# A change to a kernel

A Trainium2 kernel in raw Bass. Each change is traced through the code before it is run; then its result is given, and at the end why.

## The inputs

From the reference program:

~~~python
kernel_name = 'mk_perceiver_d2_seqx_r4_be68a6'
~~~

The reference program's inputs, by name, type and shape:

~~~text
x: float32 [16, 64, 256]
ctx_1024: float32 [16, 1601, 256]
mask_BxS2_bf0: bool [16, 1601]
L0_xattn_Wq: float32 [256, 256]
L0_xattn_bq: float32 [256]
L0_xattn_Wk: float32 [256, 256]
L0_xattn_bk: float32 [256]
L0_xattn_Wv: float32 [256, 256]
L0_xattn_bv: float32 [256]
L0_xattn_Wo: float32 [256, 256]
L0_xattn_bo: float32 [256]
L0_xattn_rel_k: float32 [5, 16]
L0_xattn_rel_v: float32 [5, 16]
L0_attn_W_q: float32 [256, 256]
L0_attn_W_dkv: float32 [256, 64]
L0_attn_W_uk: float32 [64, 256]
L0_attn_W_uv: float32 [64, 256]
L0_attn_W_o: float32 [256, 256]
L0_attn_ln_gamma: float32 [64]
L0_attn_ln_beta: float32 [64]
L0_ffn_router_w: float32 [8, 256]
L0_ffn_router_b: float32 [8]
L0_ffn_w_up: float32 [8, 512, 256]
L0_ffn_w_down: float32 [8, 256, 512]
L0_ffn_shared_w_up: float32 [1, 512, 256]
L0_ffn_shared_w_down: float32 [1, 256, 512]
L1_xattn_Wq: float32 [256, 256]
L1_xattn_bq: float32 [256]
L1_xattn_Wkv: float32 [256, 512]
L1_xattn_bkv: float32 [512]
L1_xattn_Wout: float32 [256, 256]
L1_xattn_bout: float32 [256]
L1_attn_norm_in_w: float32 [256]
L1_attn_conv_w: float32 [256, 1, 4]
L1_attn_conv_b: float32 [256]
L1_attn_q_w: float32 [256, 1024]
L1_attn_k_w: float32 [256, 1024]
L1_attn_v_w: float32 [256, 1024]
L1_attn_out_w: float32 [1024, 256]
L1_attn_alpha_w: float32 [256, 1024]
L1_attn_alpha_b: float32 [1024]
L1_attn_beta_w: float32 [256, 16]
L1_attn_beta_b: float32 [16]
L1_attn_head_norm_w: float32 [16, 64]
L1_attn_u1_w: float32 [256, 64]
L1_attn_u1_b: float32 [64]
L1_attn_u2_w: float32 [64, 256]
L1_attn_u2_b: float32 [256]
L1_attn_ff_norm_w: float32 [256]
L1_attn_ff_w1: float32 [256, 1024]
L1_attn_ff_w3: float32 [256, 1024]
L1_attn_ff_w2: float32 [1024, 256]
L1_ffn_w_gate: float32 [704, 256]
L1_ffn_w_up: float32 [704, 256]
L1_ffn_w_down: float32 [256, 704]
~~~

## The kernel

This version passes the check below. Parts that the changes do not touch are left out, as marked.

~~~python
import numpy as np
import concourse.bass as bass
from concourse import mybir
from contextlib import ExitStack
F32 = mybir.dt.float32
BF16 = mybir.dt.bfloat16
U8 = mybir.dt.uint8
ALU = mybir.AluOpType
ACT = mybir.ActivationFunctionType
AXX = mybir.AxisListType.X
B, S, D = 16, 64, 256
S2 = 1601
H, HD = 16, 16
NT = B * S // 128
KC = D // 128
NCH = -(-S2 // 128)
CHK = [min(128, S2 - 128 * c) for c in range(NCH)]
# ... lines 18 to 20 left out
RT = 4
RR = 128 // RT
HPT = RR // HD
# ... lines 24 to 27 left out
class Bank:
    def __init__(self, base=(0, 0, 0), stride=(0, 0, 0), step=0):
        self.base, self.stride, self.step = base, stride, step
# ... lines 31 to 34 left out
    def value(self, bank, local):
        return self.base[bank] + self.stride[bank] * self.step + local
def loop(nc, eng, count):
    return nc.Fori(0, count, engines=bass.OrderedEngineSet([eng.engine]), hint_back_edge=True)
class Persistent:
    def __init__(self, nc, ctx, c):
        def sb(name, shape, dt=F32):
            return ctx.enter_context(nc.sbuf_tensor(name, shape, dt))
# ... lines 43 to 46 left out
        self.ident = sb("ident", [128, 128])
# ... lines 48 to 51 left out
        self.PS = ctx.enter_context(nc.psum_tensor("banks", [128, 8, 512], F32))
        self.P = [self.PS[:, i, :] for i in range(8)]
# ... lines 54 to 56 left out
def ln_vector(dve, g, n):
# ... lines 58 to 64 left out
    dve.tensor_scalar(g.rs[:, :], g.mv[:, :, 1], 1e-5, None, ALU.add).then_inc(s["ve"], 1)
# ... lines 66 to 68 left out
    for t in range(NT):
        dve.tensor_scalar(g.XN[:, t, :], g.X[:, t, :], g.mv[:, t, 0:1], g.rs[:, t:t + 1],
                          ALU.subtract, ALU.mult).then_inc(s["xn"], 1)
def ln_most_moments(dve, g, n, m):
# ... lines 73 to 79 left out
    dve.tensor_scalar(g.rs[:, 0:NT - 1], g.mv[:, 0:NT - 1, 1], 1e-5, None, ALU.add).then_inc(s["most_ve"], 1)
# ... lines 81 to 84 left out
def ln_most_vector(dve, g, m):
# ... lines 86 to 89 left out
    for t in range(NT - 1):
        dve.tensor_scalar(g.XN[:, t, :], g.X[:, t, :], g.mv[:, t, 0:1], g.rs[:, t:t + 1],
                          ALU.subtract, ALU.mult).then_inc(s["xn"], 1)
def ln_last_vector(dve, g, n):
# ... lines 94 to 98 left out
    dve.tensor_scalar(g.rs[:, t:t + 1], g.mv[:, t, 1:2], 1e-5, None, ALU.add).then_inc(s["ve"], 1)
# ... lines 100 to 102 left out
    dve.tensor_scalar(g.XN[:, t, :], g.X[:, t, :], g.mv[:, t, 0:1], g.rs[:, t:t + 1],
                      ALU.subtract, ALU.mult).then_inc(s["xn"], 1)
# ... lines 105 to 121 left out
def ln_tensor(pe, g, n):
    s = g.sems
    for k in range(NT // 2):
        pe.wait_ge(s["xn"], NT * n + 2 * k + 2)
        for c in range(KC):
            for t in (2 * k, 2 * k + 1):
                last = pe.transpose(g.P[k][:, 256 * c + 128 * (t % 2):256 * c + 128 * (t % 2) + 128],
                                    g.XN[:, t, 128 * c:128 * c + 128], g.ident[:, :])
# ... lines 130 to 138 left out
def cross_attention(nc, g, n, m, ctx_t, w, coming, x=None, rel=None, mask=None):
    tag = f"x{n}_"
    with nc.cleanup_on_exit(), ExitStack() as ctx:
        def sb(name, shape, dt=F32):
            return ctx.enter_context(nc.sbuf_tensor(tag + name, shape, dt))
        def sem(name):
            return nc.alloc_semaphore(tag + name)
# ... lines 146 to 161 left out
        kT = sb("kT", [128, 2, 2, S2])
# ... lines 163 to 167 left out
        nm = sb("nm", [128, RT, RR])
# ... lines 169 to 207 left out
        max_full, max_read, nm_done, mb_done = sem("max_full"), sem("max_read"), sem("nm_done"), sem("mb_done")
        s_full, exp_done, av_done = sem("s_full"), sem("exp_done"), sem("av_done")
# ... lines 210 to 265 left out
        def _(sp):
            sp.dma_start(wk[:, :, :, :], w["wk"]).then_inc(wk_in, 16)
            sp.dma_start(bk[:, :], w["bk"]).then_inc(wk_in, 16)
            for k in range(NKB):
                sp.dma_start(cT[:, 0, :, KB0[k]:KB0[k] + KBS[k]], ctx_t[0, :, :, KB0[k]:KB0[k] + KBS[k]]).then_inc(ctx_in[0][k], 16)
                if k == 0 and x is not None:
                    sp.dma_start(g.X[:, :, :], x).then_inc(g.sems["x_in"], 16)
                    sp.dma_start(g.ident[:, :], g.c["ident"]).then_inc(g.sems["x_in"], 16)
# ... lines 274 to 292 left out
            with sp.Fori(0, B // 2 - 1) as i:
                for p in (0, 1):
                    for k in range(NKB):
                        sp.wait_ge(s_full, (2 * i + p) * NCH + -(-(KB0[k] + KBS[k]) // 128))
# ... lines 297 to 302 left out
        def _(pool):
# ... lines 304 to 307 left out
            def scores_table(b, p):
                if later(b):
                    pool.wait_ge(s_full, NCH * (b - 1) + 1)
# ... lines 311 to 314 left out
            def keys(bank, plan, p):
                for k in range(NKB):
# ... lines 317 to 319 left out
                    pool.tensor_copy(kbf[:, :, KB0[k]:KB0[k] + KBS[k]], kT[:, 1 - p, :, KB0[k]:KB0[k] + KBS[k]])\
# ... lines 321 to 364 left out
        def _(act):
            def key_block(bank, plan, p, k):
                for gg in range(2):
                    pb, use = plan.K[k][gg]
                    act.wait_ge(full[pb], bank.value(pb, use))
                    act.activation(kT[:, 1 - p, gg, KB0[k]:KB0[k] + KBS[k]], PJ[pb][:, 0:KBS[k]],
                                   ACT.Identity, bias=bk[:, gg:gg + 1]).then_inc(free[pb], 1)
# ... lines 372 to 377 left out
            for u in range(4):
                t, gg = divmod(u, 2)
                act.wait_ge(q_full, u + 1)
                act.activation(qT[:, gg, 512 * t:512 * t + 512], g.P[u][:, :], ACT.Identity,
                               bias=bq[:, gg:gg + 1]).then_inc(q_out, 1)
            def body(bank, plan, i, p, flags):
                ahead, attend, tail = flags
                b = 2 * i + p
                if ahead:
                    for k in range(0 if b == 0 else 1, NKB) if attend else ():
                        key_block(bank, plan, p, k)
                    if mask:
# ... lines 390 to 393 left out
                        act.activation(mb[:, None, :], mrow8[:, None, bass.ds(S2 * (b + 1), S2)], ACT.Copy, scale=mfirst[:, :])\
                           .then_inc(mb_done, 1)
                if attend:
                    if mask:
                        act.wait_ge(kbs_done, b + 1)
                    for c in range(NCH):
# ... lines 400 to 407 left out
                        act.wait_ge(s_full, NCH * b + c + 1)
                        bias = kbs[0:CHK[c], p, c:c + 1] if mask else 0.0
                        act.activation(PT[0:CHK[c], slot, :].rearrange("p (r x) -> p r x", r=RT),
                                       g.PS[0:CHK[c], 1:1 + RT, 0:WS], ACT.Exp,
                                       scale=HD ** -0.5, bias=bias).then_inc(exp_done, 1)
                    follows = next_keys(b)
                    if follows:
                        act.wait_ge(s_full, NCH * (b + 1))
# ... lines 416 to 430 left out
        def _(dve):
# ... lines 432 to 435 left out
            dve.memset(nm[:, :, :], 0.0).then_inc(set_v, 1)
            if rel:
                dve.tensor_scalar(bv[:, :], bv[:, :], rv4[:, :], None, ALU.add).then_inc(bvx_done, 1)
                dve.wait_ge(bvx_done, 1)
            dve.tensor_copy(bvx[:, :, :], bv[:, :, None].to_broadcast([128, 4, 128])).then_inc(bvx_done, 1)
            if rel:
                dve.tensor_copy(rmaskb[:, :, :], rmask[:, :, :]).then_inc(set_v, 1)
                dve.tensor_tensor(rdk[:, :], relk[:, 0:RD], relk[:, RD:RD + 1].to_broadcast([128, RD]), ALU.subtract)\
                   .then_inc(tab_done, 1)
                dve.tensor_tensor(rdv[:, :, :], relv[:, 0:RD, :], relv[:, RD:RD + 1, :].to_broadcast([128, RD, 32]),
                                  ALU.subtract).then_inc(set_v, 1)
# ... lines 447 to 455 left out
            def body(bank, plan, i, p, flags):
# ... lines 457 to 460 left out
                if ahead:
                    if later(b):
                        dve.wait_ge(s_full, NCH * b)
# ... lines 464 to 475 left out
                    if rel:
# ... lines 477 to 484 left out
                        dve.reduce_sum(Ds[:, :, :], Dj[:, :, :, :], AXX).then_inc(ds_done, 1)
# ... lines 486 to 491 left out
                def add_output():
# ... lines 493 to 496 left out
                    dve.tensor_tensor(x, x, OT[:, None, 4 * S:4 * S + D], ALU.add).then_inc(wo_read, 1)
                def maximum(u):
# ... lines 499 to 501 left out
                    dve.reduce_max(mx[:, H0[k]:H0[k] + 3:2, kb], g.PS[:, first:first + 2, 0:KBS[kb]], AXX).then_inc(max_read, 1)
# ... lines 503 to 511 left out
                def values(c):
# ... lines 513 to 517 left out
                    dve.tensor_copy(V[0:CHK[c], c % 6:c % 6 + n2, :, 0:HD],
# ... lines 519 to 533 left out
                if ahead:
# ... lines 535 to 540 left out
                    dve.tensor_reduce(nm[:, :, 0:NPR], mx[:, :, :].rearrange("p (r j) k -> p r j k", r=RT), AXX, ALU.max,
                                      negate=True).then_inc(nm_done, 1)
                    if not attend:
                        dve.wait_ge(bias_full, 1)
                        dve.tensor_tensor(bo[:, :], bo[:, :], OT[:, 0:D], ALU.add).then_inc(bias_out, 1)
                        dve.wait_ge(bias_out, 1)
                        dve.wait_ge(g.sems["xn"], NT * (n + 1))
                        dve.tensor_tensor(g.X[:, :, :], g.X[:, :, :], bo[:, None, :].to_broadcast([128, NT, D]), ALU.add)\
# ... lines 549 to 557 left out
        def _(pe):
# ... lines 559 to 595 left out
            def body(bank, plan, i, p, flags):
# ... lines 597 to 665 left out
                def scores(c):
# ... lines 667 to 672 left out
                    for gg in (0, 1):
                        for r in range(RT):
                            last = pe.matmul(SC[r][0:CHK[c], HPT * S * gg:HPT * S * gg + HPT * S],
                                             kT[rows(r), p, gg, 128 * c:128 * c + CHK[c]],
# ... lines 677 to 683 left out
                    last.then_inc(s_full, 1)
# ... lines 685 to 704 left out
                if attend:
                    pe.wait_ge(nm_done, b + 1)
                    pb = take(bank, plan.NM)
                    for r in range(RT):
                        last = pe.matmul(PJ[pb][rows(r), 0:128], nm[:, r, :], g.ident[:, :], start=True, stop=True)
# ... lines 710 to 748 left out
                for u in range(UN) if ahead and not attend else ():
                    maximum(u)
                    if u % 2:
                        k, gg = divmod(u // 2, 2)
                        key_block(Bank(SECT[1][2]), SECT[1][1][0], 0, 0, k, (gg,))
                if tail and not attend:
                    denominators()
                    output()
            run(pe, body)
            ln_tensor(pe, g, n + 1)
LAT = 64
HR = HD // 2
def latent_weights(nc, ctx, g, n, w):
    tag = f"l{n}_"
    def sb(name, shape, dt=F32):
        return ctx.enter_context(nc.sbuf_tensor(tag + name, shape, dt))
    wq, wo = sb("wq", [128, KC, D]), sb("wo", [128, 2, D])
    wd = sb("wd", [128, KC, LAT])
    wuk, wuv = sb("wuk", [128, D]), sb("wuv", [128, 2, D // 2])
    gam, bet = sb("gam", [128, LAT]), sb("bet", [128, LAT])
    cos, sin = sb("cos", [128, HR]), sb("sin", [128, HR])
    hmt = sb("hmt", [128, 2])
    causal = sb("causal", [128, S])
    wd_in, w_in = (ctx.enter_context(nc.semaphore(tag + k)) for k in ("wd_in", "w_in"))
    loads = [(wd[:, :, :], w["W_dkv"], wd_in)]
    for dst, src in ((wq[:, :, :], w["W_q"]), (gam[:, :], w["gamma"]), (bet[:, :], w["beta"]),
                     (wuk[0:LAT, :], w["W_uk"]), (wuv[LAT:128, :, :], w["W_uv"]), (cos[:, :], g.c["cos"]),
                     (sin[:, :], g.c["sin"]), (hmt[:, :], g.c["hmt"]), (causal[:, :], g.c["causal"]),
                     (wo[:, :, :], w["W_o"])):
        loads.append((dst, src, w_in))
    return (wq, wo, wd, wuk, wuv, gam, bet, cos, sin, hmt, causal, wd_in, w_in), loads
def latent_attention(nc, g, n, weights):
    tag = f"l{n}_"
    with nc.cleanup_on_exit(), ExitStack() as ctx:
        def sb(name, shape, dt=F32):
            return ctx.enter_context(nc.sbuf_tensor(tag + name, shape, dt))
        def sem(name):
            return nc.alloc_semaphore(tag + name)
        wq, wo, wd, wuk, wuv, gam, bet, cos, sin, hmt, causal, wd_in, w_in = weights
        qn, qr = sb("qn", [128, NT, D]), sb("qr", [128, NT, D])
        kn, kr = sb("kn", [128, NT, D]), sb("kr", [128, NT, D])
        ra, rb, rc, rd = (sb(k, [128, NT * H // 2, HR]) for k in ("ra", "rb", "rc", "rd"))
        lat, lat2 = sb("lat", [128, NT, LAT]), sb("lat2", [128, NT, 2, LAT])
        latT = sb("latT", [128, B * S])
        st, mv = sb("st", [128, NT, 6]), sb("mv", [128, NT, 2])
        ve, sd, rs = sb("ve", [128, NT]), sb("sd", [128, NT]), sb("rs", [128, NT])
        qb = sb("qb", [128, KC, B, 2 * S])
        kT = sb("kT", [128, KC, B * S])
# ... lines 797 to 802 stand in the diff
        bn, ve_done, sd_done, rs_done, ln = sem("bn"), sem("ve_done"), sem("sd_done"), sem("rs_done"), sem("ln")
        lt_full, lt_out, k_full, k_out, v_full, v_out, v_zero = (
# ... lines 805 to 812 stand in the diff
        HT = NT // 2
        TORDER = (("q", 0), ("q", 1), ("k", 0), ("k", 1), ("q", 2), ("q", 3), ("k", 2), ("k", 3))
        def rotate(eng, s, half, x, out, a, b):
            xv = x[:, HT * half:HT * half + HT, :].rearrange("p t (h d) -> p (t h) d", d=HD)
            ov = out[:, HT * half:HT * half + HT, :].rearrange("p t (h d) -> p (t h) d", d=HD)
            cb = cos[:, None, :].to_broadcast([128, HT * H, HR])
            sb_ = sin[:, None, :].to_broadcast([128, HT * H, HR])
            for k, (t1, t2, op) in enumerate(((cb, sb_, ALU.subtract), (sb_, cb, ALU.add))):
                if half or k:
                    eng.wait_ge(s, 6 * half + 3 * k)
                eng.tensor_tensor(a[:, :, :], xv[:, :, 0:HR], t1, ALU.mult).then_inc(s, 1)
                eng.tensor_tensor(b[:, :, :], xv[:, :, HR:HD], t2, ALU.mult).then_inc(s, 1)
                eng.wait_ge(s, 6 * half + 3 * k + 2)
                eng.tensor_tensor(ov[:, :, HR * k:HR * k + HR], a[:, :, :], b[:, :, :], op).then_inc(s, 1)
        block = ctx.enter_context(nc.Block())
        @block.gpsimd
        def _(pool):
            pool.wait_ge(g.sems["xn"], NT * (n + 1))
            pool.memset(V[0:64, :, :, 1, :], 0.0).then_inc(v_zero, 1)
            pool.wait_ge(v_zero, 1)
            pool.memset(V[64:128, :, :, 0, :], 0.0).then_inc(v_zero, 1)
            pool.wait_ge(v_zero, 2)
            pool.wait_ge(w_in, 16 * NL)
            pool.wait_ge(ln, NT + 2)
            for half in (0, 1):
                pool.wait_ge(q_out, 2 * half + 2)
                rotate(pool, rq, half, qn, qr, ra, rb)
        @block.scalar
        def _(act):
            act.wait_ge(ve_done, 1)
            act.activation(sd[:, :], ve[:, :], ACT.Sqrt).then_inc(sd_done, 1)
            for k in range(NT // 2):
                act.wait_ge(q_full, k + 1)
                act.activation(qn[:, 2 * k:2 * k + 2, :], g.P[k][:, :].rearrange("p (t n) -> p t n", t=2), ACT.Copy)\
                   .then_inc(q_out, 1)
            for k in range(2):
                act.wait_ge(lt_full, k + 1)
                act.activation(latT[:, 512 * k:512 * k + 512], g.P[5 + k][:, :], ACT.Copy).then_inc(lt_out, 1)
            for k in range(B // 4):
                act.wait_ge(v_full, k + 1)
                for o in (0, 1):
                    act.activation(V[64 * o:64 * o + 64, 4 * k:4 * k + 4, :, o, :],
                                   g.P[4 + k][64 * o:64 * o + 64, :].rearrange("p (b k d) -> p b k d", b=4, d=HD),
                                   ACT.Copy).then_inc(v_out, 1)
            act.wait_ge(w_in, 16 * NL)
            for j, (kind, k) in enumerate(TORDER):
                src = g.P[j][:, :].rearrange("p (c n) -> p c n", c=KC)
                if kind == "q":
                    act.wait_ge(t_full, j + 1)
                    for y in (0, 1):
                        act.activation(qb[:, :, 4 * k:4 * k + 4, S * y:S * y + S], src.rearrange("p c (b q) -> p c b q", q=S),
                                       ACT.Copy, scale=hmt[:, y:y + 1]).then_inc(t_out, 1)
                elif k < 2:
# ... lines 866 to 873 stand in the diff
                act.wait_ge(tr_full, b + 1)
                if b >= 1:
                    act.wait_ge(av_full, b)
                act.activation(PT[:, :, :, :], g.P[4].rearrange("p (a e q) -> p a e q", a=4, e=2), ACT.Copy).then_inc(pt_out, 1)
                if b + 2 < B:
                    exponentials(b + 2)
                act.wait_ge(av_full, b + 1)
                if b >= 2 and b % 2 == 0:
                    act.wait_ge(wo_full, b // 2)
                act.activation(oT[:, :, b % 2, :], g.P[5][:, 0:2 * S].rearrange("p (j q) -> p j q", j=2), ACT.Copy)\
# ... lines 884 to 889 stand in the diff
            dve.wait_ge(bn, NT)
            for t in range(NT):
                dve.bn_aggr(mv[:, t, :], st[:, t, :]).then_inc(bn, 1)
            dve.wait_ge(bn, 2 * NT)
            dve.tensor_scalar(ve[:, :], mv[:, :, 1], 1e-5, None, ALU.add).then_inc(ve_done, 1)
            dve.wait_ge(sd_done, 1)
            dve.reciprocal(rs[:, :], sd[:, :]).then_inc(rs_done, 1)
            dve.wait_ge(rs_done, 1)
            for t in range(NT):
# ... lines 899 to 904 stand in the diff
            dve.tensor_tensor(lat2[:, :, :, :], lat[:, :, None, :].to_broadcast([128, NT, 2, LAT]),
                              bet[:, None, None, :].to_broadcast([128, NT, 2, LAT]), ALU.add).then_inc(ln, 1)
            for half in (0, 1):
                for k in (2 * half, 2 * half + 1):
                    dve.wait_ge(k_full, k + 1)
                    dve.tensor_copy(kn[:, 2 * k:2 * k + 2, :], g.P[k][:, :].rearrange("p (t n) -> p t n", t=2)).then_inc(k_out, 1)
                dve.wait_ge(k_out, 2 * half + 2)
                rotate(dve, rk, half, kn, kr, rc, rd)
            for j, (kind, k) in enumerate(TORDER):
                if kind == "k" and k >= 2:
                    dve.wait_ge(t_full, j + 1)
                    dve.tensor_copy(kT[:, :, 256 * k:256 * k + 256],
                                    g.P[j][:, :].rearrange("p (c n) -> p c n", c=KC)).then_inc(kt_out, 1)
            steps = 0
            def done(ins):
                nonlocal steps
# ... lines 921 to 942 stand in the diff
                done(dve.reciprocal(rden[:, :], den[:, :]))
                dve.tensor_tensor(x, x, rden[:, :, None].to_broadcast([128, 8, S]), ALU.mult).then_inc(pn_done, 1)
            def add_output(i):
# ... lines 946 to 957 stand in the diff
        @block.tensor
        def _(pe):
            pe.wait_ge(wd_in, 16)
            xnt_ready(pe, g, n)
            for t in range(NT):
                for c in range(KC):
                    last = pe.matmul(g.P[4][:, LAT * t:LAT * t + LAT], g.XNT[:, c, 128 * t:128 * t + 128], wd[:, c, :],
                                     start=c == 0, stop=c == KC - 1)
            last.then_inc(lat_full, 1)
            pe.wait_ge(w_in, 16 * NL)
            for t in range(NT):
                for c in range(KC):
                    last = pe.matmul(g.P[t // 2][:, D * (t % 2):D * (t % 2) + D], g.XNT[:, c, 128 * t:128 * t + 128], wq[:, c, :],
                                     start=c == 0, stop=c == KC - 1)
                if t % 2:
                    last.then_inc(q_full, 1)
            pe.wait_ge(ln, NT + 2)
            for k in range(2):
                for t in range(4):
                    last = pe.transpose(g.P[5 + k][:, 128 * t:128 * t + 128],
                                        lat2[:, 4 * k + t, :, :].rearrange("p o d -> p (o d)"), g.ident[:, :])
                last.then_inc(lt_full, 1)
            for k in range(NT // 2):
                pe.wait_ge(q_out, k + 1)
                if k % 2 == 0:
                    pe.wait_ge(lt_out, k // 2 + 1)
                for t in (0, 1):
                    last_k = pe.matmul(g.P[k][:, D * t:D * t + D], latT[0:LAT, 128 * (2 * k + t):128 * (2 * k + t) + 128],
                                       wuk[0:LAT, :], start=True, stop=True)
                    if t:
                        last_k.then_inc(k_full, 1)
                    for b in (2 * t, 2 * t + 1):
                        for o in (0, 1):
                            last = pe.matmul(g.P[4 + k][64 * o:64 * o + 64, 128 * b:128 * b + 128],
                                             latT[LAT:128, S * (4 * k + b):S * (4 * k + b) + S], wuv[LAT:128, o, :],
                                             start=True, stop=True)
                last.then_inc(v_full, 1)
            for j, (kind, k) in enumerate(TORDER):
                src = qr if kind == "q" else kr
                pe.wait_ge(rq if kind == "q" else rk, 6 * (k // 2 + 1))
                if j < 4:
                    pe.wait_ge(k_out, j + 1)
                else:
                    pe.wait_ge(v_out, 2 * (j - 4) + 2)
                for c in range(KC):
                    for t in (0, 1):
                        last = pe.transpose(g.P[j][:, 256 * c + 128 * t:256 * c + 128 * t + 128],
                                            src[:, 2 * k + t, 128 * c:128 * c + 128], g.ident[:, :])
                last.then_inc(t_full, 1)
# ... lines 1007 to 1018 stand in the diff
                if i >= 1:
                    pe.wait_ge(x_done, i)
                for j in range(2):
# ... lines 1022 to 1027 stand in the diff
                pe.wait_ge(pn_done, b + 1)
                if b >= 1:
                    pe.wait_ge(pt_out, b)
                for a in range(4):
                    last = pe.transpose(g.P[4][:, 128 * a:128 * a + 128],
                                        sc[:, b % 3, 2 * a:2 * a + 2, :].rearrange("p h k -> p (h k)"), g.ident[:, :])
                last.then_inc(tr_full, 1)
                if b >= 2 and b % 2 == 0:
                    output(b // 2 - 1)
                if b + 3 < B:
                    scores(b + 3)
                pe.wait_ge(pt_out, b + 1)
                if b == 0:
                    pe.wait_ge(v_out, B // 2)
                    pe.wait_ge(v_zero, 2)
                else:
                    pe.wait_ge(ot_out, b)
                for k in range(8):
                    r, j = 32 * (k % 4), k // 4
                    last = pe.matmul(g.P[5][r:r + 32, S * j:S * j + S], V[:, b, k, :, :].rearrange("p o d -> p (o d)"),
                                     PT[:, k // 2, k % 2, :], start=True, stop=True)
                last.then_inc(av_full, 1)
            output(B // 2 - 1)
NR = 8
FC = F_MOE // 128
def moe(nc, g, n, w):
    tag = f"e{n}_"
    with nc.cleanup_on_exit(), ExitStack() as ctx:
        def sb(name, shape, dt=F32):
            return ctx.enter_context(nc.sbuf_tensor(tag + name, shape, dt))
        def sem(name):
            return nc.alloc_semaphore(tag + name)
        wu, wd = sb("wu", [128, 2, KC, F_MOE]), sb("wd", [128, 2, FC, D])
        wr, br = sb("wr", [128, KC, NR]), sb("br", [128, NR])
        tri = sb("tri", [128, NR, NR])
        pr = sb("pr", [128, NT, NR])
        m, den = sb("m", [128, NT]), sb("den", [128, NT])
        gt, eq = sb("gt", [128, NT, NR, NR]), sb("eq", [128, NT, NR, NR])
        rank, picked = sb("rank", [128, NT, NR]), sb("picked", [128, NT, NR])
        comb = sb("comb", [128, NT, E_MOE])
        hT = sb("hT", [128, 2, FC, 512])
        w_in, wu_in, wd_in = sem("w_in"), [sem("wu_in0"), sem("wu_in1")], [sem("wd_in0"), sem("wd_in1")]
        r_full, st, ex_done = sem("r_full"), sem("st"), sem("ex_done")
        up_full, h_out, dn_full, acc = sem("up_full"), sem("h_out"), sem("dn_full"), sem("acc")
        def run(eng, body):
            body(0, 0, True)
            body(0, 1, False)
            with loop(nc, eng, NR // 2 - 1) as i:
                body(i + 1, 0, False)
# ... lines 1077 to 1095 left out
        def _(act):
            ln_scalar(act, g, n)
            act.wait_ge(st, 2)
            act.activation(pr[:, :, :], pr[:, :, :], ACT.Exp).then_inc(ex_done, 1)
# ... lines 1100 to 1109 left out
        def _(dve):
# ... lines 1111 to 1113 left out
            dve.tensor_tensor(pr[:, :, :], g.P[0][:, 0:NT * NR].rearrange("p (t e) -> p t e", t=NT),
                              br[:, None, :].to_broadcast([128, NT, NR]), ALU.add).then_inc(st, 1)
            dve.wait_ge(st, 1)
            dve.reduce_max(m[:, :], pr[:, :, :], AXX).then_inc(acc, 1)
            dve.wait_ge(acc, 1)
            dve.tensor_tensor(pr[:, :, :], pr[:, :, :], m[:, :, None].to_broadcast([128, NT, NR]), ALU.subtract).then_inc(st, 1)
# ... lines 1120 to 1127 left out
            dve.wait_ge(ex_done, 1)
            after(dve.reduce_sum(den[:, :], pr[:, :, :], AXX))
# ... lines 1130 to 1134 left out
            after(dve.tensor_tensor(gt[:, :, :, :], gt[:, :, :, :], eq[:, :, :, :], ALU.add))
            after(dve.reduce_sum(rank[:, :, :], gt[:, :, :, :], AXX))
            after(dve.scalar_tensor_tensor(picked[:, :, :], rank[:, :, :], 1.5, pr[:, :, :], ALU.is_lt, ALU.mult))
            after(dve.reduce_sum(den[:, :], picked[:, :, :], AXX))
# ... lines 1139 to 1141 left out
            def body(i, q, first):
                e = 2 * i + q
                for t in range(NT):
# ... lines 1145 to 1147 left out
                    dve.scalar_tensor_tensor(g.X[:, t, :], g.P[4 + t % 4][:, 0:D], comb[:, t, bass.ds(e, 1)], g.X[:, t, :],
                                             ALU.mult, ALU.add).then_inc(acc, 1)
# ... lines 1150 to 1206 left out
        self.sem, self.names, self.at = sem, list(names), 0
# ... lines 1208 to 1211 left out
        self.at = (self.at + 1) % len(self.names)
        ins.then_inc(self.sem, 1)
def delta_weights(nc, ctx, g, n, w):
    tag = f"d{n}_"
    def sb(name, shape, dt=F32):
        return ctx.enter_context(nc.sbuf_tensor(tag + name, shape, dt))
# ... lines 1218 to 1224 left out
def delta_rule(nc, g, n, w, weights):
    tag = f"d{n}_"
    with nc.cleanup_on_exit(), ExitStack() as ctx:
        def sb(name, shape, dt=F32):
            return ctx.enter_context(nc.sbuf_tensor(tag + name, shape, dt))
        def sem(name):
            return nc.alloc_semaphore(tag + name)
# ... lines 1232 to 1239 left out
        idb, idqb = sb("idb", [128, 128], BF16), sb("idqb", [128, S], BF16)
# ... lines 1241 to 1243 left out
        at = sb("at", [128, 2, HP, S])
# ... lines 1245 to 1249 left out
        X, XT = XX[:, 0], XX[:, 1]
# ... lines 1251 to 1279 left out
        PE = Steps(sem("pe_steps"), ["qT", "kT", "kbT"] + [f"D{f}" for f in F] + [f"M0{f}" for f in F]
# ... lines 1281 to 1307 left out
        def banks2(k):
            return g.PS[:, k:k + 2, :].rearrange("p a n -> p (a n)")
# ... lines 1310 to 1326 left out
        def _(pool):
# ... lines 1328 to 1330 left out
            def tile(t):
                for l in range(LV - 1):
# ... lines 1333 to 1341 left out
                    for f in F if l == 0 else ():
                        pool.wait_ge(DV.sem, DV.reached(f"C0{f}", t))
                        PO.mark(pool.tensor_tensor(XT[:, f, :, :], C[0][:, f, :, :], dm[:, None, :].to_broadcast([128, HP, S]),
                                                   ALU.add), f"XT0{f}")
# ... lines 1346 to 1348 left out
        def _(act):
# ... lines 1350 to 1352 left out
            for k in range(4):
                act.wait_ge(ht_full, k + 1)
                for c in range(KC):
                    if k == 0 and c == 0:
                        act.wait_ge(setup, 1)
                    act.activation(conv_in[:, c, 4 * k:4 * k + 4, 3:S + 3],
                                   g.P[k][:, 256 * c:256 * c + 256].rearrange("p (b s) -> p b s", b=4),
                                   ACT.Copy, scale=nw[:, c:c + 1]).then_inc(ht_out, 1)
            def convolved(k):
                for c in range(KC):
                    act.wait_ge(conv_done, 8 * k + 7 + c)
                    act.activation(hcT[:, c, 256 * k:256 * k + 256], conv[:, c, 256 * k:256 * k + 256], ACT.Silu,
                                   bias=cb[:, c:c + 1]).then_inc(hc_done, 1)
# ... lines 1366 to 1372 left out
            for t in F:
                act.activation(g1T[:, 512 * t:512 * t + 512], g.P[4 + t][0:RDL, :], ACT.Silu, bias=u1b[:, :]).then_inc(g1_out, 1)
# ... lines 1375 to 1377 left out
            def finish_root(t):
                act.wait_ge(DT.sem, DT.reached("oss", t))
                AT.mark(act.activation(orn[:, :], oss[:, :], ACT.Sqrt, bias=eps[:, :], scale=1.0 / DK), "osd")
# ... lines 1381 to 1383 left out
            def projected(t, *names):
                for name in names:
                    act.wait_ge(PP.sem, PP.reached(name, t))
                    bank, j = g.P[BANK[name]], int(name[1])
                    if name[0] == "a":
                        for hp in range(4 * j, 4 * j + 4):
                            ins = act.activation(at[:, :, hp, :], bank[:, 128 * (hp % 4):128 * (hp % 4) + 128]
                                                 .rearrange("p (f s) -> p f s", f=2), ACT.Sigmoid, bias=ab[:, hp:hp + 1])
# ... lines 1392 to 1467 left out
        def _(dve):
# ... lines 1469 to 1474 left out
            dve.tensor_scalar(rs[:, :], rs[:, :], 1e-6, None, ALU.add).then_inc(ms_done, 1)
# ... lines 1476 to 1481 left out
            for k in range(4):
                dve.wait_ge(ht_out, KC * (k + 1))
                for tap in range(4):
                    for c in range(KC):
# ... lines 1486 to 1489 left out
                        else:
                            dve.wait_ge(conv_done, 8 * k + 2 * tap + c - 1)
                            dve.scalar_tensor_tensor(out, x, cw[:, c, tap:tap + 1], out, ALU.mult, ALU.add).then_inc(conv_done, 1)
            dve.wait_ge(w_in, WIN)
            dve.tensor_copy(idb[:, :], g.ident[:, :]).then_inc(setup, 1)
            dve.tensor_copy(idqb[:, :], idq[:, :]).then_inc(setup, 1)
            for k in range(4):
                dve.wait_ge(g2_full, k + 1)
                dve.tensor_tensor(gate[:, 2 * k:2 * k + 2, :], g.P[k].rearrange("p (t n) -> p t n", t=2),
                                  u2b[:, None, :].to_broadcast([128, 2, D]), ALU.add).then_inc(g2_add, 1)
            dve.wait_ge(b_full, 1)
            dve.tensor_tensor(beta[:, :, :], g.P[4][:, 0:NT * H].rearrange("p (t h) -> p t h", t=NT),
                              bb[:, None, :].to_broadcast([128, NT, H]), ALU.add).then_inc(b_add, 1)
            def after(steps, name, t):
                dve.wait_ge(steps.sem, steps.reached(name, t))
            def finish(t):
                after(AT, "OO", t)
                DT.mark(dve.reduce_sum(oss[:, :], osq, AXX), "oss")
# ... lines 1508 to 1514 left out
            def finish_out(t):
# ... lines 1516 to 1521 left out
                DT.mark(dve.tensor_tensor(y, y, gt, ALU.add), "out")
            def sums(t, k):
                after(AP, "kk" if k else "qq", t)
                DP.mark(dve.reduce_sum(ssq[:, k, :], sqk[:, :, :] if k else sq[:, :, :], AXX), "ssk" if k else "ssq")
            def normalise(t):
                after(AP, "nrm", t)
                DP.mark(dve.tensor_scalar(nrm[:, 0:2, :], nrm[:, 0:2, :], 1e-6, None, ALU.add), "eps")
# ... lines 1529 to 1537 left out
            def levels(t, before, ahead):
                def after(steps, name):
                    dve.wait_ge(steps.sem, steps.reached(name, t))
                after(PE, "kT")
# ... lines 1542 to 1602 left out
        def _(pe):
# ... lines 1604 to 1609 left out
            for k in range(4):
                pe.wait_ge(hz_done, 2 * k + 2)
                for c in range(KC):
                    for t in F:
                        last = pe.transpose(g.P[k][:, 256 * c + 128 * t:256 * c + 128 * t + 128],
                                            hz[:, 2 * k + t, 128 * c:128 * c + 128], g.ident[:, :])
# ... lines 1616 to 1662 left out
            def turn_out(t):
                pe.wait_ge(DT.sem, DT.reached("yn", t))
                flat = yn.rearrange("p h d -> p (h d)")
                for hp in range(HP):
                    last = pe.transpose(g.P[4 + hp // 4][:, 128 * (hp % 4):128 * (hp % 4) + 128], flat[:, 128 * hp:128 * hp + 128],
                                        g.ident[:, :])
# ... lines 1669 to 1677 left out
            def levels(t, before, ahead):
# ... lines 1679 to 1681 left out
                for src, bank, ready, name in ((qn, 0, (DP, "qn"), "qT"), (kn[:, :, :], 2, (DP, "kn"), "kT"), (kbn, 6, (AP, "v1"), "kbT")):
                    after(*ready)
                    if name == "kT" and before:
                        pe.wait_ge(AC.sem, all_of(AC, t))
                    flat = src.rearrange("p h d -> p (h d)")
                    for hp in range(HP):
                        last = pe.transpose(g.P[bank + hp // 4][:, 128 * (hp % 4):128 * (hp % 4) + 128],
                                            flat[:, 128 * hp:128 * hp + 128], g.ident[:, :])
# ... lines 1690 to 1712 left out
                def inverse(l, f):
# ... lines 1714 to 1720 left out
                    for e in F:
                        pe.matmul(g.P[2 + f][E[1 - e if l > 1 else e], :], idb[E[e], E[e]], idqb[E[e], None, :].to_broadcast([64, HP, S]),
# ... lines 1723 to 1797 left out
def tail_mlps(nc, g, wg, wf):
    tag = "t_"
    with nc.cleanup_on_exit(), ExitStack() as ctx:
        def sb(name, shape, dt=F32):
            return ctx.enter_context(nc.sbuf_tensor(tag + name, shape, dt))
        def sem(name):
            return nc.alloc_semaphore(tag + name)
# ... lines 1805 to 1816 left out
        for s in range(2):
            t = {k: sb(f"q{s}_" + k, [128, NBMAX]) for k in ("am", "sc", "r")}
# ... lines 1819 to 1832 left out
        step, v_full, m_full = sem("step"), sem("v_full"), sem("m_full")
# ... lines 1834 to 1857 left out
        def _(act):
            magnitudes = 0
            def magnitude(s, nb):
# ... lines 1861 to 1863 left out
                act.activation(sets[s]["m"][:, 0:nb, :], sets[s]["v"][:, 0:nb, :], ACT.Abs, scale=BINADE).then_inc(m_full, 1)
# ... lines 1865 to 1893 left out
            for k in range(4):
                act.wait_ge(zt_full, k + 1)
                for c in range(KC):
                    act.activation(g.XNT[:, c, 256 * k:256 * k + 256], g.P[k][:, 256 * c:256 * c + 256], ACT.Copy,
                                   scale=fw[:, c:c + 1]).then_inc(zt_out, 1)
# ... lines 1899 to 1925 left out
        def _(dve):
            steps = rounded = 0
            def done(ins):
                nonlocal steps
                steps += 1
                ins.then_inc(step, 1)
                dve.wait_ge(step, steps)
            def wide(x, nb):
                return x[:, 0:nb, None].to_broadcast([128, nb, QB])
            def scale_blocks(s, src):
                nb, t = src.shape[1], sets[s]
                done(dve.tensor_reduce(t["am"][:, 0:nb], src, AXX, ALU.max, apply_absolute_value=True))
                done(dve.tensor_scalar(t["sc"][:, 0:nb], t["am"][:, 0:nb], 1.0 / 6.0, 1e-12, ALU.mult, ALU.max))
                done(dve.reciprocal(t["r"][:, 0:nb], t["sc"][:, 0:nb]))
                dve.scalar_tensor_tensor(t["v"][:, 0:nb, :], src, SHRINK, wide(t["r"], nb), ALU.mult, ALU.mult).then_inc(v_full, 1)
            def round_blocks(s, out, full, before_out=None):
# ... lines 1942 to 1947 left out
                done(dve.scalar_tensor_tensor(v, m, FLOOR, v, ALU.max, ALU.add))
                done(dve.scalar_tensor_tensor(v, m, FLOOR, v, ALU.max, ALU.subtract))
                if before_out:
                    before_out()
                dve.scalar_tensor_tensor(out, v, -1.0, wide(t["sc"], nb), ALU.mult, ALU.mult).then_inc(full, 1)
# ... lines 1953 to 1960 left out
            dve.scalar_tensor_tensor(rs[:, :], ms[:, :], 1e-6, mv[:, :, 1], ALU.add, ALU.add).then_inc(ms_done, 1)
# ... lines 1962 to 1966 left out
            dve.tensor_tensor(g.X[:, :, :], g.X[:, :, :], g.XN[:, :, :], ALU.add).then_inc(xy, 1)
# ... lines 1968 to 1986 left out
            def normalise(t):
# ... lines 1988 to 1990 left out
                dve.tensor_scalar(g.XN[:, t, :], g.X[:, t, :], lmv[:, t, 0:1], lrs[:, t:t + 1],
                                  ALU.subtract, ALU.mult).then_inc(lxn, 1)
            for t in range(NT):
                dve.wait_ge(o_full, t + 1)
                dve.tensor_tensor(g.X[:, t, :], g.X[:, t, :], g.P[4 + t % 4][:, 0:D], ALU.add).then_inc(x_mid, 1)
# ... lines 1996 to 2000 left out
                dve.tensor_scalar(lve[:, t:t + 1], lmv[:, t, 1:2], 1e-5, None, ALU.add).then_inc(lve_done, 1)
# ... lines 2002 to 2011 left out
            def add(t):
                dve.wait_ge(dn_full, t + 1)
                x = g.X[:, t:t + 1, :]
                dve.tensor_tensor(x, x, g.P[7][:, None, 0:D], ALU.add).then_inc(x_done, 1)
            for t in range(NT):
# ... lines 2017 to 2034 left out
                if t >= 1:
                    add(t - 1)
            add(NT - 1)
        @block.tensor
        def _(pe):
            for k in range(4):
                pe.wait_ge(z_done, 2 * k + 2)
                for c in range(KC):
                    for t in (0, 1):
                        last = pe.transpose(g.P[k][:, 256 * c + 128 * t:256 * c + 128 * t + 128],
                                            z[:, 2 * k + t, 128 * c:128 * c + 128], g.ident[:, :])
# ... lines 2046 to 2058 left out
            def transpose_weights(k):
                pe.wait_ge(w_full, k + 1)
                for c in (0, 1):
# ... lines 2062 to 2064 left out
                    for f in range(3):
                        if k < 4:
                            last = pe.transpose(pt[:, 128 * f:128 * f + 128], wgu[:, 3 * k + f, 128 * c:128 * c + 128], g.ident[:, :])
                        else:
                            fc = 3 * c + f
                            last = pe.transpose(pt[:, 128 * f:128 * f + 128],
                                                wdn[:, k - 4, 128 * fc:128 * fc + 128], g.ident[:, :])
                    last.then_inc(wt_full, 1)
            def transpose_x(t):
# ... lines 2074 to 2076 left out
                for c in range(KC):
                    last = pe.transpose(g.P[4][:, 128 * c:128 * c + 128], xq[:, 128 * c:128 * c + 128], g.ident[:, :])
# ... lines 2079 to 2091 left out
            def transpose_h(t):
                pe.wait_ge(hq_full, t + 1)
                for c in (0, 1):
                    if t >= 1:
                        pe.wait_ge(th_out, 2 * (t - 1) + c + 1)
                    for f in range(3):
                        fc = 3 * c + f
                        last = pe.transpose(g.P[5 + c][:, 128 * f:128 * f + 128],
                                            hq[:, 128 * fc:128 * fc + 128], g.ident[:, :])
# ... lines 2101 to 2140 left out
def _tiled(w):
    w = w.reshape(w.shape[:-1] + (RT, 2, HPT, HD))
    return np.ascontiguousarray(np.moveaxis(w, -3, -4).reshape(w.shape[:-4] + (2, 128)))
def _spread(w):
    out = np.zeros((4, 32, 4) + w.shape[1:], w.dtype)
    out[:, 0:HD] = np.moveaxis(w.reshape((4, 4, HD) + w.shape[1:]), 0, 2)
# ... lines 2147 to 2153 left out
def _constants():
# ... lines 2155 to 2165 left out
    c = {
        "ident": np.eye(128), "hmt": p[:, None] % RR // HD == np.arange(HPT)[None], "pmask": p[:, None] % RR == np.arange(NPR)[None], "mfirst": np.where(p[:, None] % RR == 0, NEG, 0.0),
        "selden": p[:, None] == 32 * (p[None] // 32) + HD,
# ... lines 2169 to 2172 left out
        "hmask8": p[:, None] // HD == np.arange(8)[None],
        "causal": np.where(np.arange(S)[None] <= p[:, None] % S, 0.0, NEG),
# ... lines 2175 to 2181 left out
def _arrays(i):
# ... lines 2183 to 2191 left out
    a["rel_k"] = np.tile(rk.T, (128 // HD, 1))
    relv = np.zeros((128, RD + 1, 32), rv.dtype)
    relv[:, :, 0:HD] = rv[None]
    a["rel_v"] = relv
    v4 = np.zeros((4, 32, 1), rv.dtype)
    v4[:, 0:HD, 0] = rv[None, RD]
# ... lines 2198 to 2201 left out
    a["la_W_uv"] = i["L0_attn_W_uv"].reshape(LAT, 4, 2, 2, HD).transpose(0, 2, 1, 3, 4).reshape(LAT, 2, D // 2)
    a["la_W_o"] = _chunked(i["L0_attn_W_o"].reshape(4, 2, 2, HD, D).transpose(0, 2, 1, 3, 4).reshape(D, D))
# ... lines 2204 to 2262 left out
~~~

## The check

Each version is built for the chip and then run in the instruction-level simulator with its race detector on. The run must end, and the outputs must be finite and agree with the reference within bounds. A version can fail by a data race, a semaphore race, a deadlock, NaN or inf, wrong values, a read of memory that it has not written, or a refusal by the build. The simulator fills memory that was never written with NaN and refuses most reads of bytes that still belong to an earlier tile. The race detector takes semaphore waits and drains, with what follows from them, as order. Queue order serves between TensorE's matmuls and transposes, except in the row-tile case below; on another engine it does not order a compute instruction's write after an earlier compute instruction's read, whatever the distance. It also counts as data races, when nothing orders them, two engines on one PSUM bank and 32-partition quadrant, reads included; two matmuls from different row tiles of one tiling mode into one bank and quadrant; and two Pool instructions in which different Q7 cores both read or both write the same 16 partitions, the cores being counted from each operand's start partition. A wait on an engine's compute instruction covers its earlier compute instructions. Most reads of SBUF or PSUM bytes last written under another tensor's name are refused, padding included.

## Change 1, to the kernel above

~~~diff
--- before.py
+++ after.py
@@ -797,6 +797,8 @@
         V = sb("V", [128, B, 8, 2, HD])
         sc = sb("sc", [128, 3, 8, S])
         m, den, rden = sb("m", [128, 8]), sb("den", [128, 8]), sb("rden", [128, 8])
+        nm = sb("nm", [128, 3, 8])
+        idb, causalb = sb("idb", [128, 128], BF16), sb("causalb", [128, 4, S], BF16)
         PT = sb("PT", [128, 4, 2, S])
         oT = sb("oT", [128, 2, 2, S])
         lat_full, q_full, q_out = sem("lat_full"), sem("q_full"), sem("q_out")
@@ -805,8 +807,8 @@
             sem("lt_full"), sem("lt_out"), sem("k_full"), sem("k_out"), sem("v_full"), sem("v_out"), sem("v_zero"))
         rq, rk = sem("rq"), sem("rk")
         t_full, t_out, kt_out = sem("t_full"), sem("t_out"), sem("kt_out")
-        s_full, s_read, step, sub_done, ex_done, pn_done = (
-            sem("s_full"), sem("s_read"), sem("step"), sem("sub_done"), sem("ex_done"), sem("pn_done"))
+        s_full, step, nm_done, ex_done, pn_done, mask_in = (
+            sem("s_full"), sem("step"), sem("nm_done"), sem("ex_done"), sem("pn_done"), sem("mask_in"))
         tr_full, pt_out, av_full, ot_out, wo_full, x_done = (
             sem("tr_full"), sem("pt_out"), sem("av_full"), sem("ot_out"), sem("wo_full"), sem("x_done"))
         NL = 10
@@ -866,8 +868,10 @@
                     act.wait_ge(t_full, j + 1)
                     act.activation(kT[:, :, 256 * k:256 * k + 256], src, ACT.Copy).then_inc(t_out, 1)
             def exponentials(b):
-                act.wait_ge(sub_done, b + 1)
-                act.activation(sc[:, b % 3, :, :], sc[:, b % 3, :, :], ACT.Exp, scale=HD ** -0.5).then_inc(ex_done, 1)
+                act.wait_ge(nm_done, b + 1)
+                for x in range(8):
+                    act.activation(sc[:, b % 3, x, :], g.P[2 * (b % 2) + x % 2][:, S * (x // 2):S * (x // 2) + S], ACT.Exp,
+                                   bias=nm[:, b % 3, x:x + 1], scale=HD ** -0.5).then_inc(ex_done, 1)
             exponentials(0)
             exponentials(1)
             for b in range(B):
@@ -884,6 +888,7 @@
                    .then_inc(ot_out, 1)
         @block.vector
         def _(dve):
+            dve.tensor_copy(idb[:, :], g.ident[:, :]).then_inc(mask_in, 1)
             dve.wait_ge(lat_full, 1)
             for t in range(NT):
                 dve.bn_stats(st[:, t, :], g.P[4][:, LAT * t:LAT * t + LAT]).then_inc(bn, 1)
@@ -899,6 +904,7 @@
                 dve.tensor_scalar(lat[:, t, :], g.P[4][:, LAT * t:LAT * t + LAT], mv[:, t, 0:1], rs[:, t:t + 1],
                                   ALU.subtract, ALU.mult).then_inc(ln, 1)
             dve.wait_ge(w_in, 16 * NL)
+            dve.tensor_copy(causalb[:, :, :], causal[:, None, :].to_broadcast([128, 4, S])).then_inc(mask_in, 1)
             dve.wait_ge(ln, NT)
             dve.tensor_tensor(lat[:, :, :], lat[:, :, :], gam[:, None, :].to_broadcast([128, NT, LAT]), ALU.mult).then_inc(ln, 1)
             dve.wait_ge(ln, NT + 1)
@@ -921,22 +927,18 @@
                 steps += 1
                 ins.then_inc(step, 1)
                 dve.wait_ge(step, steps)
-            def shift(b):
-                x = sc[:, b % 3, :, :]
+            def maxima(b):
                 dve.wait_ge(s_full, b + 1)
+                if b >= 1:
+                    dve.wait_ge(nm_done, b)
+                done(dve.reduce_max(m[:, :].rearrange("p (y o) -> p o y", o=2),
+                                    g.PS[:, 2 * (b % 2):2 * (b % 2) + 2, 0:4 * S].rearrange("p o (y k) -> p o y k", k=S), AXX))
                 if b >= 3:
-                    dve.wait_ge(tr_full, b - 2)
-                dve.tensor_tensor(x.rearrange("p (c r) k -> p c r k", c=KC),
-                                  g.PS[:, 0:4, 0:2 * S].rearrange("p r (c k) -> p c r k", c=KC),
-                                  causal[:, None, None, :].to_broadcast([128, KC, 4, S]), ALU.add).then_inc(s_read, 1)
-                dve.wait_ge(s_read, b + 1)
-                if b >= 1:
-                    dve.wait_ge(sub_done, b)
-                done(dve.reduce_max(m[:, :], x, AXX))
-                dve.tensor_tensor(x, x, m[:, :, None].to_broadcast([128, 8, S]), ALU.subtract).then_inc(sub_done, 1)
+                    dve.wait_ge(ex_done, 8 * (b - 2))
+                dve.tensor_scalar(nm[:, b % 3, :], m[:, :], -HD ** -0.5, None, ALU.mult).then_inc(nm_done, 1)
             def normalise(b):
                 x = sc[:, b % 3, :, :]
-                dve.wait_ge(ex_done, b + 1)
+                dve.wait_ge(ex_done, 8 * (b + 1))
                 done(dve.reduce_sum(den[:, :], x, AXX))
                 if b >= 1:
                     dve.wait_ge(pn_done, b)
@@ -946,12 +948,12 @@
                 dve.wait_ge(wo_full, i + 1)
                 y = g.X[:, i:i + 1, :]
                 dve.tensor_tensor(y, y, g.P[6][:, None, 0:D], ALU.add).then_inc(x_done, 1)
-            shift(0)
-            shift(1)
+            maxima(0)
+            maxima(1)
             for b in range(B):
                 normalise(b)
                 if b + 2 < B:
-                    shift(b + 2)
+                    maxima(b + 2)
                 if b >= 2 and b % 2 == 0:
                     add_output(b // 2 - 1)
             add_output(B // 2 - 1)
@@ -1007,12 +1009,16 @@
             pe.wait_ge(t_out, 10)
             pe.wait_ge(kt_out, 2)
             def scores(b):
-                if b >= 1:
-                    pe.wait_ge(s_read, b)
+                banks = g.P[2 * (b % 2)], g.P[2 * (b % 2) + 1]
+                if b >= 2:
+                    pe.wait_ge(ex_done, 8 * (b - 1))
+                for o in (0, 1):
+                    pe.matmul(banks[o][:, 0:4 * S], idb[:, :], causalb.rearrange("p y k -> p (y k)"), start=True, stop=False)
                 for c in range(KC):
                     for r in range(4):
-                        last = pe.matmul(g.P[r][:, S * c:S * c + S], qb[32 * r:32 * r + 32, c, b, :],
-                                         kT[32 * r:32 * r + 32, c, S * b:S * b + S], start=True, stop=True)
+                        y = 2 * c + r // 2
+                        last = pe.matmul(banks[r % 2][:, S * y:S * y + S], qb[32 * r:32 * r + 32, c, b, :],
+                                         kT[32 * r:32 * r + 32, c, S * b:S * b + S], start=False, stop=y == 3)
                 last.then_inc(s_full, 1)
             def output(i):
                 pe.wait_ge(ot_out, 2 * i + 2)
@@ -1022,6 +1028,7 @@
                     last = pe.matmul(g.P[6][:, 0:D], oT[:, j, :, :].rearrange("p e q -> p (e q)"), wo[:, j, :],
                                      start=j == 0, stop=j == 1)
                 last.then_inc(wo_full, 1)
+            pe.wait_ge(mask_in, 2)
             for b in range(3):
                 scores(b)
             for b in range(B):
~~~

### Trace

1. The hunks.
- Adds SBUF `nm` [128,3,8] fp32, `idb` [128,128] bf16 and `causalb` [128,4,S] bf16.
- Drops `s_read` and `sub_done`; adds `nm_done` and `mask_in`.
- `exponentials`: 8 activations per batch read PSUM bank `2*(b%2)+x%2` and `nm`, write `sc`, and add 8 to `ex_done`.
- DVE copies `g.ident` to `idb` and `causal` to `causalb`; each increments `mask_in`.
- `shift` becomes `maxima`: it reads banks `2*(b%2)` and `+1`, and writes `m` and `nm`.
- `normalise` waits for `ex_done >= 8*(b+1)`; the calls are renamed.
- `scores`: two mask matmuls, then eight score matmuls into `banks[r % 2]` with `start=False`.
- `pe.wait_ge(mask_in, 2)` stands before the first `scores`.

2. Are the new names written before they are read? `idb` and `causalb` are written whole by the two DVE copies, and PE reads them only after `mask_in >= 2`. The `causalb` copy follows `dve.wait_ge(w_in, 16 * NL)`, and the `causal` load counts on `w_in`. The `idb` copy has no wait in front of it. `g.ident` is loaded in `cross_attention` under `x_in`; the lines that order DVE after that load are left out. `nm[:, b % 3, :]` is read by ACT after `nm_done >= b + 1`, which its own write raises. The growth is 96 + 256 + 512 = 864 bytes per partition.

3. Are the operands legal? The mask matmul is bf16 by bf16, K = 128, N = 4·64 = 256 fp32 columns, which fits one bank. `reduce_max` has one PSUM input and an SBUF output. ACT reads PSUM with a `[128,1]` SBUF bias. The value of `NEG` is left out, so its bf16 rounding cannot be checked.

4. Do the indices agree? Score (c, r) goes to bank o = r % 2, column block y = 2c + r // 2. The old head index was x = 4c + r. ACT reads bank x % 2 = r % 2 and block x // 2 = 2c + r // 2, the same place. `m` is viewed `(y o)`, so x = 2y + o; for c=1, r=2 this is y=3, o=0, x=6 = 4+2. The exponent is scale·s + (−scale·max), equal to the old scale·(s − max). For the accumulation, `start=True` clears the bank's bits and sets columns 0:256 on all four quadrants; each score matmul then adds onto the mask. The arithmetic matches the old code if the writes land in order.

5. Can the waits deadlock? PE: `scores(0)` and `scores(1)` have no `ex_done` wait; `scores(2)` needs `ex_done >= 8`. DVE `maxima(0)` needs `s_full >= 1` and gives `nm_done = 1`; ACT `exponentials(0)` gives 8. In loop trip b, PE runs `scores(b+3)` and needs `ex_done >= 8(b+2)`, meaning `exponentials(b+1)`. ACT issues that in trip b−1, or before the loop for b=0. `maxima(b+2)` needs `s_full >= b+3`, from PE trip b−1. For b=5, `scores(8)` needs 56, from `exponentials(6)` in ACT trip 4, which needs `maxima(6)` and so `scores(6)` from PE trip 3. The last, `scores(15)` in trip 12, needs 112 of a final 128. Every wait points to an earlier trip, so no cycle forms. Each new semaphore has a single incrementing engine.

6. Do two engines meet on the score banks? For batch b, DVE reads after `s_full >= b+1`. ACT reads after `nm_done >= b+1`, and the instruction raising it follows `done(reduce_max)`, so ACT follows DVE's read. PE rewrites the pair in `scores(b+2)` after `ex_done >= 8(b+1)`, which covers ACT's reads and, through `nm_done`, DVE's. While ACT reads banks 0 and 1, DVE reads and PE writes banks 2 and 3. The first writes into banks 0 to 3 follow `pe.wait_ge(t_out, 10)`; ACT counts 4·2 + 2 = 10 reads of the transposes there, so that reuse is covered.

7. What went with `shift`? Its wait `tr_full >= b - 2` guarded the rewrite of `sc[:, b % 3]` against the PE transposes of batch b−3. ACT is now the writer: `exponentials(b+2)` overwrites the slot of batch b−1, after `act.wait_ge(tr_full, b + 1)`, which covers those transposes and, through `pn_done`, DVE's normalise. `m` is rewritten after `nm_done >= b`. `nm` slot b%3 is rewritten after `ex_done >= 8(b-2)`, the end of `exponentials(b-3)`; b=3 waits for 8. These reuses are all guarded.

8. Do the score matmuls collide among themselves? The operands are `qb[32 * r:32 * r + 32, ...]` and `kT[32 * r:32 * r + 32, ...]`, so K = 32 and each r is its own row tile at partition 0, 32, 64 or 96. The output has M = 2S = 128 partitions, all four quadrants. The old code sent row tile r to `g.P[r]`, four separate banks. For b=0, c=0 the new code issues:
- r=0: bank 0, columns 0:64
- r=1: bank 1, columns 0:64
- r=2: bank 0, columns 64:128
- r=3: bank 1, columns 64:128

For c=1, r=0 returns to bank 0 at 128:192 and r=2 at 192:256. Row tiles 0 and 64 both write bank 0, and tiles 32 and 96 both write bank 1, on every quadrant. Is there a wait between them? The only increment is `last.then_inc(s_full, 1)` after all eight, and the loop holds no `wait_ge`. The Trainium skill, page "PSUM — Partial Sum Buffer", states that different row tiles cannot access the same bank at the same time and that software must synchronise them; it reports the collision error at four or more fp32 columns per matmul, and these have 64. Disjoint columns do not help, since the unit is bank and quadrant. The check excludes row tiles from TensorE queue order, so the r=0 and r=2 matmuls are unordered writes into bank 0.

9. The mask matmuls are full 128-row matmuls, a different tiling mode from the 32-row tiles. The check names only pairs within one tiling mode, so their order with the score matmuls is at most a second occurrence of the same kind of fault.

10. Weighing. Steps 2 to 7 close on initialisation, legality, indices, semaphores and buffer reuse, with the order of the `g.ident` load and the value of `NEG` unseen. Step 8 does not close: the r=0 and r=2 matmuls of `scores(0)` share bank 0 with nothing ordering them, on every schedule, before any exponential of this layer runs. A refusal by the build is possible but no printed line shows one. The forecast is a data race, a PSUM bank conflict between row tiles in the first `scores` call.

Verdict before the run: it fails with a data race (chance of passing: 5 in 100).

### Result

The version failed with a data race.

~~~text
PsumBankConflict: PSUM bank conflict (core 0): PE WRITE(banks) and the earlier PE WRITE(banks) both use PSUM bank 0, partitions 0-31, and nothing orders them: the earlier instruction is PE instruction #7983 and engine PE is only synchronized with PE instructions through #7980. PSUM collision: two Tensor Engine matmuls from different row tiles (stationary operands at SBUF partitions 0 and 64, tiling mode 32x128) write the same PSUM bank quadrant (partitions 0-127 and 0-127) without ordering. The PE array runs different row tiles of one tiling mode concurrently; on trn2 this is NRT error 1004 (PSUM_COLLISION) at 4 or more fp32 columns per matmul and silently wrong sums at 1-2 columns.
Prior Instruction I-12980 :  PE Matmult out=[dt.float32@banks_set:[[4096, 128], [1, 64]]] in=[dt.float32@l1_kT_set:[[2048, 32], [1, 64]], dt.float32@l1_qb_set:[[4096, 32], [1, 128]]] start_tensor_calc=False stop_tensor_calc=False tile_size=(32, 128) tile_position=(0, 0) 
Current Instruction I-12982 :  PE Matmult out=[dt.float32@banks_set+64:[[4096, 128], [1, 64]]] in=[dt.float32@l1_kT_set+131072:[[2048, 32], [1, 64]], dt.float32@l1_qb_set+262144:[[4096, 32], [1, 128]]] start_tensor_calc=False stop_tensor_calc=False tile_size=(32, 128) tile_position=(64, 0) 
~~~

## Trying a fix

Step 8: `I-12980` is r=0 at `tile_position=(0, 0)`, `I-12982` is r=2 at `(64, 0)`, both in bank 0. A repair within two banks per batch can put a completion wait or an explicit drain before r=2 and r=3; with each output on all four quadrants, two banks leave no room to separate four row tiles.

~~~diff
--- before.py
+++ after.py
@@ -929,5 +929,5 @@
                 dve.wait_ge(step, steps)
             def maxima(b):
-                dve.wait_ge(s_full, b + 1)
+                dve.wait_ge(s_full, 2 * b + 2)
                 if b >= 1:
                     dve.wait_ge(nm_done, b)
@@ -1015,10 +1015,13 @@
                 for o in (0, 1):
                     pe.matmul(banks[o][:, 0:4 * S], idb[:, :], causalb.rearrange("p y k -> p (y k)"), start=True, stop=False)
-                for c in range(KC):
-                    for r in range(4):
-                        y = 2 * c + r // 2
-                        last = pe.matmul(banks[r % 2][:, S * y:S * y + S], qb[32 * r:32 * r + 32, c, b, :],
-                                         kT[32 * r:32 * r + 32, c, S * b:S * b + S], start=False, stop=y == 3)
-                last.then_inc(s_full, 1)
+                for h in (0, 1):
+                    if h:
+                        pe.wait_ge(s_full, 2 * b + 1)
+                    for c in range(KC):
+                        for r in (2 * h, 2 * h + 1):
+                            y = 2 * c + h
+                            last = pe.matmul(banks[r % 2][:, S * y:S * y + S], qb[32 * r:32 * r + 32, c, b, :],
+                                             kT[32 * r:32 * r + 32, c, S * b:S * b + S], start=False, stop=y == 3)
+                    last.then_inc(s_full, 1)
             def output(i):
                 pe.wait_ge(ot_out, 2 * i + 2)
~~~

Each half puts one row tile in each bank, and the wait for `2 * b + 1` orders the second half after the first. `s_full` now rises by two per batch; its only other waiter, `maxima`, asks for `2 * b + 2`. No semaphore or memory is added, and y=3 still comes last in each bank. The risks left are the mask's accumulation and the unseen `NEG`, which the first fault may have hidden; they weigh less than the closed order. Chance of passing: 86 in 100.

The patched version passed the check.

The run confirms that one completion wait between the halves satisfies the check; the patched version was not run on a chip. It also shows that the mask's accumulation and `NEG` give outputs within the bounds. The patch cures the fault and keeps the two-bank layout. It gives up the overlap of row tiles 0 and 32 with 64 and 96, within a batch. Four banks per batch would also separate them, but would cost the double buffering.

## Why change 1 failed

The Trainium skill, page "PSUM — Partial Sum Buffer", gives the rule: different row tiles must not use one bank at the same time, and software must order them. Before the change, `g.P[r][:, S * c:S * c + S]` gave each row tile its own bank; c=0 and c=1 met there from the same row tile, in queue order.

The trace in hindsight. Step 8 decided it and named the reported pair. One sentence of step 5 is false: not every wait points to an earlier trip, since `exponentials(b + 2)` in ACT's trip b waits for `maxima(b + 2)` in DVE's trip b. That `maxima` needs `scores(b + 2)`, which PE issues before its trip b, so these waits still form no cycle, and the forecast does not rest on it. Step 6 misplaces its count: the ten reads that `t_out` counts are of banks 0 to 5, six of them of banks 0 to 3 and four of banks 4 and 5. The wait for 10 still covers the reuse of banks 0 to 3. Step 2 rested on left-out lines for the order of the `g.ident` load, and step 3 on the unseen value of `NEG`; the patched version passed with both unchanged. The results settle step 10's doubt about the build. Step 9's doubt is settled for the check too: the patched version keeps the mask matmuls before the score matmuls with no wait between them, and no race was reported. The accumulation in step 4 and the later waits in steps 5 to 7 were run in the patched version, where `s_full` rises by two per batch and `maxima` waits for `2 * b + 2`.

To carry over. When a change remaps the PSUM outputs of matmuls whose operands are slices in different row tiles, such as the 32-partition slices here, list the bank and quadrants for each row tile. Two row tiles of one tiling mode that write one bank and quadrant need a semaphore wait or a drain between them, or outputs that share no bank and quadrant, even when their columns are disjoint.
